# Earlier filling of the score stacks at start-up: order of the fill DMAs and their waits, of the Pool memsets, and of the first mask row on the Vector engine

A Trainium2 kernel in raw Bass, reviewed for correctness before it was run.

## The reference

~~~python
import numpy as np
import jax
import jax.numpy as jnp
def _softmax(x, axis=-1):
    return jax.nn.softmax(x, axis=axis)
def _gelu(x):
    return jax.nn.gelu(x, approximate=True)
def _silu(x):
    return jax.nn.silu(x)
def _sigmoid(x):
    return jax.nn.sigmoid(x)
def _layernorm(x, axis=-1, eps=1e-05):
    m = jnp.mean(x, axis=axis, keepdims=True)
    v = jnp.var(x, axis=axis, keepdims=True)
    return (x - m) / jnp.sqrt(v + eps)
def _scatter_add(tgt, idx, src, axis=0):
    return tgt.at[idx].add(src)
def _segment_sum(src, seg, n):
    return jax.ops.segment_sum(src, seg, n)
kernel_name = 'mk_cond_seq_d2_seqx_r4_060ba0'
def setup_inputs(seed: int=0):
    np.random.seed(seed)
    _w = jnp.asarray
    def _rec_inputs():
        import jax
        import jax.numpy as jnp
        _rk = jax.random.key(seed)
        x = 7.22e-05 + 1 * jax.random.normal(jax.random.fold_in(_rk, 1), (4, 512, 256), jnp.float32)
        _lenS = 512 - jax.random.randint(jax.random.fold_in(_rk, 7), (4,), 0, max(1, 512 // 4) + 1, jnp.int32)
        _lenS2 = 512 - jax.random.randint(jax.random.fold_in(_rk, 8), (4,), 0, max(1, 512 // 4) + 1, jnp.int32)
        cond_2048 = 0.00386106 + 1.00199 * jax.random.normal(jax.random.fold_in(_rk, 11), (4, 512), jnp.float32)
        _validS = jnp.arange(512)[None, :] < _lenS[:, None]
        _validS2 = jnp.arange(512)[None, :] < _lenS2[:, None]
        _causal = jnp.tril(jnp.ones((512, 512), dtype=bool))
        mask_BxS_ff1 = jnp.where(jnp.ones((4, 512), dtype=bool), 1.0, 0.0).astype(jnp.float32)
        mask_BxS_ik0 = jnp.where(jnp.broadcast_to(_validS[:, :], (4, 512)), 0, 1).astype(jnp.int32)
        return (x, cond_2048, mask_BxS_ff1, mask_BxS_ik0)
    x, cond_2048, mask_BxS_ff1, mask_BxS_ik0 = _rec_inputs()
    def _L0_cond_setup():
        import jax, jax.numpy as jnp
        import numpy as np
        B, T, D, H, TE = (8, 256, 256, 16, 512)
        LN_EPS = 1e-05
        def layer_norm(x, w, b):
            m = jnp.mean(x, axis=-1, keepdims=True)
            v = jnp.var(x, axis=-1, keepdims=True)
            return (x - m) / jnp.sqrt(v + LN_EPS) * w + b
        key = jax.random.key(seed)
        ks = jax.random.split(key, 8)
        s = lambda k, sh: jax.random.normal(k, sh, jnp.float32) * 0.02
        return dict(x=jax.random.normal(ks[0], (B, T, D), jnp.float32), emb=jax.random.normal(ks[1], (B, TE), jnp.float32), src_mask=jnp.ones((B, T), jnp.float32), norm_w=jnp.ones((D,), jnp.float32), norm_b=jnp.zeros((D,), jnp.float32), q_w=s(ks[2], (D, D)), q_b=jnp.zeros((D,), jnp.float32), k_w=s(ks[3], (D, D)), k_b=jnp.zeros((D,), jnp.float32), v_w=s(ks[4], (D, D)), v_b=jnp.zeros((D,), jnp.float32), emb_w=s(ks[5], (TE, 2 * D)), emb_b=jnp.zeros((2 * D,), jnp.float32), sb_norm_w=jnp.ones((D,), jnp.float32), sb_norm_b=jnp.zeros((D,), jnp.float32), out_w=s(ks[6], (D, D)), out_b=jnp.zeros((D,), jnp.float32))
    _L0_cond_all = _L0_cond_setup()
    _L0_cond_in = {k: v for k, v in _L0_cond_all.items() if k in ('norm_w', 'norm_b', 'q_w', 'q_b', 'k_w', 'k_b', 'v_w', 'v_b', 'emb_w', 'emb_b', 'sb_norm_w', 'sb_norm_b', 'out_w', 'out_b')}
    del _L0_cond_all
    def _L1_cond_setup():
        import jax, jax.numpy as jnp
        import numpy as np
        H = 16
        LN_EPS = 1e-05
        def _layernorm(x, scale, bias):
            mu = jnp.mean(x, axis=-1, keepdims=True)
            var = jnp.var(x, axis=-1, keepdims=True)
            return (x - mu) * jax.lax.rsqrt(var + LN_EPS) * scale + bias
        key = jax.random.key(seed)
        ks = jax.random.split(key, 8)
        B, T, D, E = (4, 1024, 256, 512)
        s = 0.02
        return {'x': jax.random.normal(ks[0], (B, T, D), jnp.float32), 'emb': jax.random.normal(ks[1], (B, E), jnp.float32), 'src_mask': jax.random.randint(ks[2], (B, T), 0, 2).astype(jnp.int32), 'norm_scale': jnp.ones((D,), jnp.float32), 'norm_bias': jnp.zeros((D,), jnp.float32), 'Wq': jax.random.normal(ks[3], (D, D), jnp.float32) * s, 'bq': jnp.zeros((D,), jnp.float32), 'Wk': jax.random.normal(ks[4], (D, D), jnp.float32) * s, 'bk': jnp.zeros((D,), jnp.float32), 'Wv': jax.random.normal(ks[5], (D, D), jnp.float32) * s, 'bv': jnp.zeros((D,), jnp.float32), 'film_emb_W': jax.random.normal(ks[6], (E, 2 * D), jnp.float32) * s, 'film_emb_b': jnp.zeros((2 * D,), jnp.float32), 'film_norm_scale': jnp.ones((D,), jnp.float32), 'film_norm_bias': jnp.zeros((D,), jnp.float32), 'film_out_W': jax.random.normal(ks[7], (D, D), jnp.float32) * s, 'film_out_b': jnp.zeros((D,), jnp.float32)}
    _L1_cond_all = _L1_cond_setup()
    _L1_cond_in = {k: v for k, v in _L1_cond_all.items() if k in ('norm_scale', 'norm_bias', 'Wq', 'bq', 'Wk', 'bk', 'Wv', 'bv', 'film_emb_W', 'film_emb_b', 'film_norm_scale', 'film_norm_bias', 'film_out_W', 'film_out_b')}
    del _L1_cond_all
    return {'x': x, 'cond_2048': cond_2048, 'mask_BxS_ff1': mask_BxS_ff1, 'mask_BxS_ik0': mask_BxS_ik0, 'L0_cond_norm_w': _L0_cond_in['norm_w'], 'L0_cond_norm_b': _L0_cond_in['norm_b'], 'L0_cond_q_w': _L0_cond_in['q_w'], 'L0_cond_q_b': _L0_cond_in['q_b'], 'L0_cond_k_w': _L0_cond_in['k_w'], 'L0_cond_k_b': _L0_cond_in['k_b'], 'L0_cond_v_w': _L0_cond_in['v_w'], 'L0_cond_v_b': _L0_cond_in['v_b'], 'L0_cond_emb_w': _L0_cond_in['emb_w'], 'L0_cond_emb_b': _L0_cond_in['emb_b'], 'L0_cond_sb_norm_w': _L0_cond_in['sb_norm_w'], 'L0_cond_sb_norm_b': _L0_cond_in['sb_norm_b'], 'L0_cond_out_w': _L0_cond_in['out_w'], 'L0_cond_out_b': _L0_cond_in['out_b'], 'L1_cond_norm_scale': _L1_cond_in['norm_scale'], 'L1_cond_norm_bias': _L1_cond_in['norm_bias'], 'L1_cond_Wq': _L1_cond_in['Wq'], 'L1_cond_bq': _L1_cond_in['bq'], 'L1_cond_Wk': _L1_cond_in['Wk'], 'L1_cond_bk': _L1_cond_in['bk'], 'L1_cond_Wv': _L1_cond_in['Wv'], 'L1_cond_bv': _L1_cond_in['bv'], 'L1_cond_film_emb_W': _L1_cond_in['film_emb_W'], 'L1_cond_film_emb_b': _L1_cond_in['film_emb_b'], 'L1_cond_film_norm_scale': _L1_cond_in['film_norm_scale'], 'L1_cond_film_norm_bias': _L1_cond_in['film_norm_bias'], 'L1_cond_film_out_W': _L1_cond_in['film_out_W'], 'L1_cond_film_out_b': _L1_cond_in['film_out_b']}
def reference(x, cond_2048, mask_BxS_ff1, mask_BxS_ik0, L0_cond_norm_w, L0_cond_norm_b, L0_cond_q_w, L0_cond_q_b, L0_cond_k_w, L0_cond_k_b, L0_cond_v_w, L0_cond_v_b, L0_cond_emb_w, L0_cond_emb_b, L0_cond_sb_norm_w, L0_cond_sb_norm_b, L0_cond_out_w, L0_cond_out_b, L1_cond_norm_scale, L1_cond_norm_bias, L1_cond_Wq, L1_cond_bq, L1_cond_Wk, L1_cond_bk, L1_cond_Wv, L1_cond_bv, L1_cond_film_emb_W, L1_cond_film_emb_b, L1_cond_film_norm_scale, L1_cond_film_norm_bias, L1_cond_film_out_W, L1_cond_film_out_b):
    import jax
    import jax.numpy as jnp
    def _L0_cond_ref(x, emb, src_mask, norm_w, norm_b, q_w, q_b, k_w, k_b, v_w, v_b, emb_w, emb_b, sb_norm_w, sb_norm_b, out_w, out_b):
        import jax, jax.numpy as jnp
        import numpy as np
        B, T, D, H, TE = (8, 256, 256, 16, 512)
        LN_EPS = 1e-05
        def layer_norm(x, w, b):
            m = jnp.mean(x, axis=-1, keepdims=True)
            v = jnp.var(x, axis=-1, keepdims=True)
            return (x - m) / jnp.sqrt(v + LN_EPS) * w + b
        Bx, Tx, Dx = x.shape
        xn = layer_norm(x, norm_w, norm_b)
        q = (xn @ q_w + q_b).reshape(Bx, Tx, H, -1)
        k = (xn @ k_w + k_b).reshape(Bx, Tx, H, -1)
        att = jnp.einsum('bnhl,bmhl->bnmh', q, k)
        mask = src_mask.reshape(Bx, 1, Tx, 1)
        att = att + (1.0 - mask) * -1000000.0
        att = jax.nn.softmax(att, axis=2)
        v = ((xn @ v_w + v_b) * src_mask[:, :, None]).reshape(Bx, Tx, H, -1)
        y = jnp.einsum('bnmh,bmhl->bnhl', att, v).reshape(Bx, Tx, Dx)
        e = jax.nn.silu(emb) @ emb_w + emb_b
        scale, shift = jnp.split(e[:, None, :], 2, axis=2)
        h = layer_norm(y, sb_norm_w, sb_norm_b) * (1.0 + scale) + shift
        h = jax.nn.silu(h) @ out_w + out_b
        return x + h
    def _L1_cond_ref(x, emb, src_mask, norm_scale, norm_bias, Wq, bq, Wk, bk, Wv, bv, film_emb_W, film_emb_b, film_norm_scale, film_norm_bias, film_out_W, film_out_b):
        import jax, jax.numpy as jnp
        import numpy as np
        H = 16
        LN_EPS = 1e-05
        def _layernorm(x, scale, bias):
            mu = jnp.mean(x, axis=-1, keepdims=True)
            var = jnp.var(x, axis=-1, keepdims=True)
            return (x - mu) * jax.lax.rsqrt(var + LN_EPS) * scale + bias
        B, T, D = x.shape
        dh = D // H
        xn = _layernorm(x, norm_scale, norm_bias)
        q = xn @ Wq + bq
        k = xn @ Wk + bk
        v = xn @ Wv + bv
        mask = (src_mask == 1)[:, :, None]
        k = jnp.where(mask, -jnp.inf, k)
        v = jnp.where(mask, 0.0, v)
        q = q.reshape(B, T, H, dh).transpose(0, 2, 1, 3)
        k = k.reshape(B, T, H, dh).transpose(0, 2, 1, 3)
        v = v.reshape(B, T, H, dh).transpose(0, 2, 1, 3)
        q = jax.nn.softmax(q, axis=-1)
        k = jax.nn.softmax(k, axis=2)
        attn = jnp.einsum('bhse,bhsd->bhed', k, v)
        y = jnp.einsum('bhtd,bhed->bhte', q, attn)
        y = y.transpose(0, 2, 1, 3).reshape(B, T, D)
        emb_out = jax.nn.silu(emb) @ film_emb_W + film_emb_b
        scale, shift = jnp.split(emb_out, 2, axis=-1)
        h = _layernorm(y, film_norm_scale, film_norm_bias) * (1.0 + scale[:, None, :]) + shift[:, None, :]
        h = jax.nn.silu(h) @ film_out_W + film_out_b
        return x + h
    x = _L0_cond_ref(x, cond_2048, mask_BxS_ff1, L0_cond_norm_w, L0_cond_norm_b, L0_cond_q_w, L0_cond_q_b, L0_cond_k_w, L0_cond_k_b, L0_cond_v_w, L0_cond_v_b, L0_cond_emb_w, L0_cond_emb_b, L0_cond_sb_norm_w, L0_cond_sb_norm_b, L0_cond_out_w, L0_cond_out_b)
    x = _L1_cond_ref(x, cond_2048, mask_BxS_ik0, L1_cond_norm_scale, L1_cond_norm_bias, L1_cond_Wq, L1_cond_bq, L1_cond_Wk, L1_cond_bk, L1_cond_Wv, L1_cond_bv, L1_cond_film_emb_W, L1_cond_film_emb_b, L1_cond_film_norm_scale, L1_cond_film_norm_bias, L1_cond_film_out_W, L1_cond_film_out_b)
    return x
_drawn_inputs = setup_inputs
def setup_inputs(seed=0):
    import zlib
    import numpy as np
    out = dict(_drawn_inputs(seed))
    spreads = {'L0_cond_norm_w': (1.0, 0.6),
     'L0_cond_norm_b': (0.0, 0.1),
     'L0_cond_q_b': (0.0, 0.8),
     'L0_cond_k_b': (0.0, 0.8),
     'L0_cond_v_b': (0.0, 0.1),
     'L0_cond_emb_b': (0.0, 0.1),
     'L0_cond_sb_norm_w': (1.0, 0.2),
     'L0_cond_sb_norm_b': (0.0, 0.303),
     'L0_cond_out_b': (0.0, 0.1),
     'L1_cond_norm_scale': (1.0, 0.2),
     'L1_cond_norm_bias': (0.0, 0.1),
     'L1_cond_bq': (0.0, 0.451),
     'L1_cond_bk': (0.0, 0.8),
     'L1_cond_bv': (0.0, 0.1),
     'L1_cond_film_emb_b': (0.0, 0.1),
     'L1_cond_film_norm_scale': (1.0, 0.2),
     'L1_cond_film_norm_bias': (0.0, 0.382),
     'L1_cond_film_out_b': (0.0, 0.1)}
    factors = {'L0_cond_q_w': 2.698, 'L1_cond_Wk': 3.318}
    for name, (base, spread) in spreads.items():
        noise = np.random.default_rng([zlib.crc32(name.encode()), seed]).standard_normal(out[name].shape)
        drawn = base * np.exp(spread * noise) if base else spread * noise
        out[name] = jnp.asarray(drawn.astype(out[name].dtype))
    for name, factor in factors.items():
        out[name] = (out[name] * factor).astype(out[name].dtype)
    return out
~~~

## The kernel before

This version passed the check below.

Parts that the change does not touch are left out, as marked.

~~~python
import concourse.bass as bass
from concourse import mybir
from contextlib import ExitStack
F32 = mybir.dt.float32
F32R = mybir.dt.float32r
BF16 = mybir.dt.bfloat16
I32 = mybir.dt.int32
ALU = mybir.AluOpType
ACT = mybir.ActivationFunctionType
AX = mybir.AxisListType
P = 128
LN_EPS = 1e-5
MASK_PENALTY = 1e6
HIDDEN_KEY = -1e30
RSQRT_GUESS = 1597463007.0
NEWTON_STEPS = 3
ROW_MASK = 64
ROW_MAX = 96
ROWS_SCORE = 96
ROWS_SHIFTED = 98
PLACES = {
    0: [[], [("v", 0)], [], [("ye", 3), ("v", 1)]],
# ... lines 23 to 38 left out
NEXT = ("zt", "qk", "ln_next", "ls_next", "z_next")
OWN = ("v", "c", "ye", "yt")
PREPARE = ("w_late", "film_rows", "film_turn", "bias_rows", "bias_turn")
NO_PRODUCT = ("w_late", "ye", "hi_a", "hi_c", "k1e", "k1n", "ls_a", "ls_b", "ls_c", "ls_next", "ln_a", "ln_b", "ln_c", "ln_next", "z_a", "z_b", "z_c", "z_next", "softmax_q")
WITH_PRODUCT = [piece for k in range(16) for place in PLACES[k] for piece in place if piece[0] not in NO_PRODUCT]
W_BANKS = 3
BANK = {piece: i % W_BANKS for some in (True, False)
        for i, piece in enumerate(piece for piece in WITH_PRODUCT if (piece[0] in PREPARE) == some)}
def film_seq_kernel(nc, x, cond_2048, mask_BxS_ff1, mask_BxS_ik0,
                    norm_w0, norm_b0, q_w0, q_b0, k_w0, k_b0, v_w0, v_b0, emb_w0, emb_b0,
# ... lines 49 to 51 left out
    B, T, D = x.shape
    E = cond_2048.shape[1]
    H, DH = 16, 16
    TT = T // P
    KC = D // P
    EC = E // P
    HG = 4
    G = H // HG
    PV_PLACE = 2
    M_BANKS = 5 - W_BANKS
    M_HEAD = 32
    LEAD = 6
    assert T == 512 and D == H * DH == 256 and B == 4 and 2 * D == E
    ctx = ExitStack()
    with ctx:
        def sb(name, shape, dt=F32, scope=ctx):
            return scope.enter_context(nc.sbuf_tensor(name, shape, dt))
        def sem(name):
            return ctx.enter_context(nc.semaphore(name))
# ... lines 71 to 88 left out
        mrow = sb("mrow", [1, T])
        mrow_hi = sb("mrow_hi", [1, T], F32R)
        mrow_lo = sb("mrow_lo", [1, T], F32R)
        zt_hi = sb("zt_hi", [P, KC, T], F32R)
        zt_lo = sb("zt_lo", [P, KC, T], F32R)
        qk_hi = sb("qk_hi", [P, 2, KC, T], F32R)
        qk_lo = sb("qk_lo", [P, 2, KC, T], F32R)
        v_aug = sb("v_aug", [P, TT, H * (DH + 1) + M_HEAD - DH - 1])
        probs = sb("probs", [P, 2, TT, T])
# ... lines 98 to 115 left out
        s_ps, m_ps, y_ps, w_ps = [
            [ctx.enter_context(nc.psum_tensor(f"{name}_ps{i}", [P, T], F32)) for i in range(count)]
            for name, count in (("s", 2), ("m", M_BANKS), ("y", 1), ("w", W_BANKS))]
        BANKS = [(bank, None) for bank in w_ps] + [(bank, "m_red") for bank in m_ps] + [
            (bank, "exp") for bank in s_ps]
        M_COUNT = H * TT
        M_BANK = [i % M_BANKS for i in range(M_COUNT - 1)] + [1]
        M_AGO = [next(a for a in range(1, M_COUNT) if M_BANK[i - a] == M_BANK[i]) for i in range(M_COUNT)]
        VW = DH + 1
# ... lines 125 to 130 left out
        cond_set, film_mm, film_set = sem("cond_set"), sem("film_mm"), sem("film_set")
        w_hi_set, w_lo_set, stack_set = sem("w_hi_set"), sem("w_lo_set"), sem("stack_set")
        PER = {}
        def batch_sem(name, per):
# ... lines 135 to 139 left out
        S = {name: batch_sem(name, per) for name, per in dict(
            x_in=16, mrow_in=16, mrow_shift=1, mrow_hi=1, mrow_lo=1, mcol=1, own=1, film_now=2,
            bn_next=12, newton_next=4 * NEWTON_STEPS + 1, z_next=4,
            bn_a=12, newton_a=4 * NEWTON_STEPS + 1, z_a=4,
            bn_b=12, newton_b=4 * NEWTON_STEPS + 1, z_b=4,
            bn_c=12, newton_c=4 * NEWTON_STEPS + 1, z_c=4,
            zt_mm=2, zt_hi=2, zt_lo=2, qk_mm=4, qk_hi=4, qk_lo=4, v_mm=2, v_set=4,
            m_mm=64, m_red=64, c_mm=4, c_hi=4, c_lo=4,
            s_mm=64, exp=64, pv=64, y_ev=4, yt_mm=4, y_rec=4, y_set=4,
# ... lines 149 to 156 left out
        c_in = [sem("c_in0"), sem("c_in1")]
        fill = [sem(f"fill{g}") for g in range(G)]
        early = ExitStack()
        wraw = sb("wraw", [P, 3, KC, D], F32, early)
# ... lines 161 to 167 left out
        early.close()
        qs, ks = [None] * G, [None] * G
        for g in reversed(range(G)):
            qs[g] = sb(f"q_stack{g}", [P, HG, T], F32R)
            ks[g] = sb(f"k_stack{g}", [P, HG, T], F32R)
        late = ExitStack()
        wraw_late = sb("wraw_late", [P, 5, KC, D], F32, late)
# ... lines 175 to 197 left out
        EB = 16
        CD = 24
        MC = 40
# ... lines 201 to 210 left out
        FILM_STEPS = 11
# ... lines 212 to 225 left out
        LAST_ONLY = [(name, n) for k in range(H) for place in PLACES[k] for name, n in place
                     if name not in NEXT + OWN + PREPARE or (name in ("ye", "yt") and n == G - 1)]
        TAIL_TURN = {}
# ... lines 229 to 231 left out
        START_TURN = {("zt", 0): 0, ("zt", 1): 1, ("qk", 0): 2, ("qk", 1): W_BANKS + M_BANKS,
# ... lines 233 to 238 left out
            return BANK[name, n]
        def bank_of(name, n, b, in_tail):
            return None if name in NO_PRODUCT else BANKS[turn_of(name, n, b, in_tail)][0]
        def batches(eng, step, prepared, tail):
            for k in range(H):
                step(0, k, True, False)
            prepared()
            with eng.Fori(1, B - 1) as b:
                for k in range(H):
                    step(b, k, False, False)
            for k in range(H):
                step(B - 1, k, False, True)
            tail(B - 1)
        @block.sync
        def _(sp):
            def words(ap):
                return ap.bitcast(F32)
            for i, v in enumerate((norm_w0, norm_b0, norm_w1, norm_b1)):
                sp.dma_start(nrows[KC * i:KC * i + KC, :], v.rearrange("(c p) -> c p", p=P)).then_inc(norm_in, 16)
            row = 0
            for v, n in ((film_w0, KC), (film_b0, KC), (film_w1, KC), (film_b1, KC), (emb_b0, EC), (emb_b1, EC)):
                sp.dma_start(vrows[row:row + n, :], v.rearrange("(c p) -> c p", p=P)).then_inc(vec_in, 16)
                row += n
            sp.dma_start(vrows[CD - 8:CD - 8 + B * EC, :], cond_2048.rearrange("b (k p) -> (b k) p", p=P)).then_inc(vec_in, 16)
            sp.dma_start(vrows[MC - 8:MC - 8 + B * TT, :], mask_BxS_ff1.rearrange("b (t p) -> (b t) p", p=P)).then_inc(vec_in, 16)
            sp.dma_start(hrows_i[:, :], mask_BxS_ik0.rearrange("b (t p) -> (b t) p", p=P)).then_inc(vec_in, 16)
            sp.dma_start(wraw[:, V0, :, :], v_w0.rearrange("(c p) n -> p c n", p=P)).then_inc(wv_in, 16)
            for i, w in enumerate((k_w1, q_w1, v_w1, out_w0, out_w1)):
                sp.dma_start(wraw_late[:, i, :, :], w.rearrange("(c p) n -> p c n", p=P)).then_inc(w_late_in, 16)
            for i, w in enumerate((emb_w0, emb_w1)):
                sp.dma_start(embw[:, i, :, :], w.rearrange("(c p) n -> p c n", p=P)).then_inc(emb_in, 16)
            for i, v in enumerate((out_b0, out_b1)):
                sp.dma_start(outb[:, i, :], v.rearrange("(a n) -> a n", a=1).broadcast_to([P, D])).then_inc(outb_in, 16)
            def fill_group(b, g):
                mc, part = g // 2, slice(64 * (g % 2), 64 * (g % 2) + 64)
                for stack, i, order in ((qs[g], 0, (qk_hi, qk_hi, qk_lo, qk_lo)),
                                        (ks[g], 1, (qk_hi, qk_lo, qk_hi, qk_lo))):
                    for r, src in enumerate(order):
                        sp.dma_start(words(stack[DH * r:DH * r + DH, :, :]), words(src[part, i, mc, :]))\
                          .then_inc(fill[g], 16)
                for r, src in enumerate((mrow_hi, mrow_lo)):
                    sp.dma_start(words(ks[g][ROW_MASK + r:ROW_MASK + r + 1, :, :]),
                                 words(src[:, :]).unsqueeze(1).broadcast_to([1, HG, T])).then_inc(fill[g], 16)
            def shift_rows(b, g):
                sp.wait_ge(S["c_lo"], at("c_lo", b, g + 1))
                for r, src in enumerate((crow_hi, crow_lo)):
                    dst = qs[g][ROW_MAX + r:ROW_MAX + r + 1, :, :]
                    sp.dma_start(words(dst).rearrange("a h (t p) -> a (h t) p", p=P), words(src[:, :]))\
                      .then_inc(c_in[g % 2], 16)
            def step(b, k, first, last):
                if k in (0, 7, 9, 13) and not (last and k > 0):
                    h = k + LEAD
                    sp.wait_ge(S["m_red"], at("m_red", b, TT * h + 1))
                    if first and k == 0:
                        sp.wait_ge(stack_set, 12)
                    fill_group(*{0: (b, 3), 7: (b + 1, 0), 9: (b + 1, 1), 13: (b + 1, 2)}[k])
                if k in (2, 6, 10):
                    shift_rows(b, (k + 2) // 4)
                if not last and k == 14:
                    shift_rows(b + 1, 0)
            sp.wait_ge(S["mrow_lo"], 1)
            for g in range(3):
                sp.wait_ge(stack_set, 3 * g + 3)
                sp.wait_ge(S["qk_lo"], 2 * (g // 2) + 2)
                fill_group(0, g)
            shift_rows(0, 0)
            def tail(b):
                sp.wait_ge(S["stored"], at("stored", b + 1, 16))
            batches(sp, step, lambda: None, tail)
        def newton_fused(dve, which, name, b):
            t = ln[which]
            s, done = S[name], 0
            def after(ins, count=1):
                nonlocal done
                done += count
                ins.then_inc(s, count)
                dve.wait_ge(s, at(name, b, done))
            for _ in range(NEWTON_STEPS):
                after(dve.tensor_tensor(t["t"][:, :], t["y"][:, :], t["y"][:, :], ALU.mult))
                after(dve.tensor_tensor(t["t"][:, :], t["t"][:, :], t["nhalf"][:, :], ALU.mult))
                after(dve.scalar_tensor_tensor(t["y"][:, :], t["t"][:, :], 1.5, t["y"][:, :],
                                               ALU.add, ALU.mult), 2)
            dve.tensor_tensor(t["shift"][:, :], t["nmean"][:, :], t["y"][:, :], ALU.mult).then_inc(s, 1)
        def newton(pool, which, name, b):
            t = ln[which]
            s, done = S[name], 0
            def after(ins):
                nonlocal done
                done += 1
                ins.then_inc(s, 1)
                pool.wait_ge(s, at(name, b, done))
            for _ in range(NEWTON_STEPS):
                after(pool.tensor_tensor(t["t"][:, :], t["y"][:, :], t["y"][:, :], ALU.mult))
                after(pool.tensor_tensor(t["t"][:, :], t["t"][:, :], t["nhalf"][:, :], ALU.mult))
                after(pool.tensor_tensor(t["t"][:, :], t["t"][:, :], three_halves[:, :], ALU.add))
                after(pool.tensor_tensor(t["y"][:, :], t["y"][:, :], t["t"][:, :], ALU.mult))
            pool.tensor_tensor(t["shift"][:, :], t["nmean"][:, :], t["y"][:, :], ALU.mult).then_inc(s, 1)
        NEWTON = 4 * NEWTON_STEPS + 1
        STATS = TT + 8
        LN_OF = {"next": ("next", x_in, x_in), "a": ("last", y0, zn), "b": ("last", x_res, zn),
                 "c": ("last", yk, zn)}
        @block.gpsimd
        def _(pool):
            pool.memset(ident[:, :], 0.0).then_inc(ident_set, 1)
            pool.wait_ge(ident_set, 1)
            pool.affine_select(out=ident[:, :], in_=ident[:, :], compare_op=ALU.not_equal, fill=1.0,
                               base=0, pattern=[[-1, P]], channel_multiplier=1).then_inc(ident_set, 1)
            for i, v in enumerate((q_b0, k_b0, v_b0)):
                pool.dma_start(brow[:, i, :], v.rearrange("(a n) -> a n", a=1)).then_inc(bias_in, 16)
            def piece(name, n, b, in_tail=False):
                if name.startswith("ls_"):
                    which = name[3:]
                    pool.wait_ge(S[f"bn_{which}"], at(f"bn_{which}", b, STATS))
                    if not in_tail:
                        newton(pool, LN_OF[which][0], f"newton_{which}", b)
                if name == "z_a":
                    pool.wait_ge(S["res_in"], at("res_in", b, 16))
                    if isinstance(b, int) and b == 0:
                        pool.wait_ge(outb_in, 32)
                    pool.tensor_tensor(x_res[:, :, :], x_res[:, :, :],
                                       outb[:, 0:1, :].broadcast_to([P, TT, D]), ALU.add)\
                        .then_inc(S["res_b"], 1)
                if name == "z_b":
                    pool.wait_ge(S["z_b"], at("z_b", b, 4))
                    pool.tensor_tensor(x_res[:, :, :], x_res[:, :, :],
                                       outb[:, 1:2, :].broadcast_to([P, TT, D]), ALU.add)\
                        .then_inc(S["res_c"], 1)
                if name in ("hi_a", "hi_c") and not in_tail:
                    f = "f" + name[-1]
                    pool.wait_ge(S[f + "_hi"], at(f + "_hi", b, n + 1))
                    pool.tensor_tensor(at_lo[:, n, :], film_h[:, n, :], at_hi[:, n, :].bitcast(F32),
                                       ALU.subtract).then_inc(S[f + "_lo"], 1)
            def step(b, k, first, last):
                for place in range(4):
                    for name, n, bb in pieces(k, place, b, first, last):
                        piece(name, n, bb)
            def tail(b):
                for name, n in LAST_ONLY:
                    piece(name, n, b, True)
            def stack_rows(g):
                for i, (rows, value) in enumerate(((qs[g][ROW_MASK:ROW_MAX, :, :], 1.0),
                                                   (ks[g][ROW_MASK:ROW_MAX, :, :], 0.0),
                                                   (ks[g][ROW_MAX:ROWS_SHIFTED, :, :], 1.0))):
                    pool.memset(rows.bitcast(F32), value).then_inc(stack_set, 1)
                    pool.wait_ge(stack_set, 3 * g + i + 1)
            pool.wait_ge(ones_set, 2)
            piece("ls_next", 0, 0)
            pool.memset(v_aug[:, :, :], 1.0).then_inc(const_set, 1)
            pool.memset(blocks[:, :], 1.0).then_inc(const_set, 1)
            for i, v in enumerate((k_b1, q_b1, v_b1)):
                pool.dma_start(brow_late[:, i, :], v.rearrange("(a n) -> a n", a=1)).then_inc(bias_late_in, 16)
            pool.wait_ge(const_set, 2)
            stack_rows(0)
            stack_rows(1)
            bview = blocks[:, :].rearrange("p (n e) -> p n e", e=DH)
            pool.affine_select(out=bview, in_=bview, compare_op=ALU.is_ge, fill=0.0,
                               base=0, pattern=[[-DH, P // DH], [0, DH]], channel_multiplier=1).then_inc(const_set, 1)
            pool.wait_ge(const_set, 3)
            pool.affine_select(out=bview, in_=bview, compare_op=ALU.is_ge, fill=0.0,
                               base=DH - 1, pattern=[[DH, P // DH], [0, DH]], channel_multiplier=-1).then_inc(const_set, 1)
            pool.wait_ge(const_set, 4)
            pool.wait_ge(w_lo_set, 6)
            pool.wait_ge(bias_set, 5)
            pool.wait_ge(cols_set, 3)
            stack_rows(2)
            stack_rows(3)
            batches(pool, step, lambda: None, tail)
        @block.scalar
        def _(act):
            act.dma_start(x_in[:, :, :], tiles(x[0])).then_inc(S["x_in"], 16)
            for i, w in enumerate((q_w0, k_w0)):
                act.dma_start(wraw[:, i, :, :], w.rearrange("(c p) n -> p c n", p=P)).then_inc(wqk_in, 16)
            act.dma_start(mrow[:, :], mask_BxS_ff1[0:1, :]).then_inc(S["mrow_in"], 16)
            def weight_hi(w):
                for c in range(KC):
                    if w in (O0, O1):
                        act.activation(wh[:, w, c, :], raw(w, c), ACT.Copy).then_inc(w_hi_set, 1)
                    else:
                        act.activation(wh[:, w, c, :], raw(w, c), ACT.Copy, scale=scale_col(w, c)).then_inc(w_hi_set, 1)
            def piece(name, n, b, in_tail=False):
                w_now = bank_of(name, n, b, in_tail)
                if name == "zt":
                    if n == 0 and not (isinstance(b, int) and b == 0):
                        act.wait_ge(S["v_mm"], at("v_mm", b - 1, 2))
                    act.wait_ge(S["zt_mm"], at("zt_mm", b, n + 1))
                    act.activation(zt_hi[:, n, :], w_now[:, :], ACT.Copy).then_inc(S["zt_hi"], 1)
                elif name == "qk":
                    mc, i = n // 2, n % 2
                    if i == 0 and not (isinstance(b, int) and b == 0):
                        act.wait_ge(fill[2 * mc], 160 * b)
                        act.wait_ge(fill[2 * mc + 1], 160 * b)
                    act.wait_ge(S["qk_mm"], at("qk_mm", b, n + 1))
                    act.activation(qk_hi[:, i, mc, :], w_now[:, :], ACT.Identity,
                                   bias=bias_cols[:, 2 * i + mc:2 * i + mc + 1]).then_inc(S["qk_hi"], 1)
                elif name == "v":
                    act.wait_ge(S["v_mm"], at("v_mm", b, n + 1))
# ... lines 435 to 473 left out
                elif name in ("z_a", "z_b", "z_c", "z_next"):
                    which = name[2:]
                    scratch, src, dst = LN_OF[which]
                    t = ln[scratch]
                    act.wait_ge(S[f"newton_{which}"], at(f"newton_{which}", b, NEWTON))
                    for i in range(TT):
                        act.activation(dst[:, i, :], src[:, i, :], ACT.Identity, scale=t["y"][:, i:i + 1],
                                       bias=t["shift"][:, i:i + 1]).then_inc(S[f"z_{which}"], 1)
                elif name == "k1n":
# ... lines 483 to 502 left out
            def load_mask(b):
                if not isinstance(b, int) or b > 0:
                    act.wait_ge(fill[G - 1], 160 * b)
                act.dma_start(mrow[:, :], mask_BxS_ff1[bass.ds(b, 1), :]).then_inc(S["mrow_in"], 16)
            def load_last(b):
                act.wait_ge(S["stored"], at("stored", b, 16))
                act.dma_start(x_res[:, :, :], tiles(x[b])).then_inc(S["res_in"], 16)
                act.dma_start(hide[:, :].bitcast(I32), mask_BxS_ik0[bass.ds(b, 1), :].broadcast_to([P, T])).then_inc(S["hide_in"], 16)
            def store(b):
                act.wait_ge(S["oc_set"], at("oc_set", b, 2))
# ... lines 513 to 532 left out
            def tail(b):
                for name, n in LAST_ONLY:
                    piece(name, n, b, True)
                    if name == "ye":
                        load_last(b)
# ... lines 538 to 559 left out
        def _(dve):
            nm = nc.vector
            def statistics(which, b, part, wait=None):
                scratch, src, _ = LN_OF[which]
                t = ln[scratch]
                s, name, done = S[f"bn_{which}"], f"bn_{which}", 0 if part == 0 else TT
# ... lines 566 to 571 left out
                if part == 0:
                    for i in range(TT):
                        wait(i)
                        then(dve.bn_stats(t["stats"][:, i, :], src[:, i, :]))
                    return
                settled()
# ... lines 578 to 624 left out
            weight_lo(K0)
            def piece(name, n, b, in_tail=False):
                w_now = bank_of(name, n, b, in_tail)
                if name.startswith("ln_"):
# ... lines 629 to 640 left out
                elif name in ("z_a", "z_b"):
                    if name == "z_a":
                        dve.tensor_copy(film_now[:, :, 0, :].unsqueeze(3), film_s[:, :, :, bass.ds(b, 1)]).then_inc(S["film_now"], 1)
                        dve.tensor_copy(film_now[:, :, 1, :].unsqueeze(3), film_t[:, :, :, bass.ds(b, 1)]).then_inc(S["film_now"], 1)
                        dve.tensor_copy(own_now[:, :], own_key[:, bass.ds(b * TT, TT)]).then_inc(S["own"], 1)
                    else:
# ... lines 647 to 653 left out
                elif name == "qk":
                    mc, i = n // 2, n % 2
                    dve.wait_ge(S["qk_hi"], at("qk_hi", b, n + 1))
                    dve.scalar_tensor_tensor(qk_lo[:, i, mc, :], w_now[:, :],
                                             bias_cols[:, 2 * i + mc:2 * i + mc + 1],
                                             qk_hi[:, i, mc, :].bitcast(F32), ALU.add, ALU.subtract)\
                       .then_inc(S["qk_lo"], 1)
                elif name == "c":
                    dve.wait_ge(S["c_mm"], at("c_mm", b, n + 1))
# ... lines 663 to 669 left out
                elif name == "yt":
# ... lines 671 to 676 left out
                    dve.tensor_tensor(dst, heads[:, :, :, 0:DH],
                                      recip[:, :].rearrange("p (t h) -> p t h", h=HG).unsqueeze(3)
                                      .broadcast_to([P, TT, HG, DH]), ALU.mult).then_inc(S["y_set"], 1)
                elif name in ("film_a", "film_c"):
                    f = "f" + name[-1]
# ... lines 682 to 698 left out
                elif name == "k1":
# ... lines 700 to 703 left out
                    dve.wait_ge(S["k1_b"], at("k1_b", b, n + 1))
                    dve.tensor_reduce(k1max[:, n:n + 1], k1[:, n, :], AX.X, ALU.max, negate=True)\
                       .then_inc(S["k1_max"], 1)
                elif name == "qv":
# ... lines 708 to 711 left out
                    dve.tensor_tensor(q1[:, n, :].rearrange("p (h d) -> p h d", h=H), qv,
                                      q1max[:, n, :].unsqueeze(2).broadcast_to([P, H, DH]), ALU.subtract)\
                       .then_inc(S["q1_sub"], 1)
                elif name == "w_late":
# ... lines 716 to 719 left out
                elif name == "film_turn":
                    dve.wait_ge(film_mm, 3)
                    dve.tensor_tensor(emb_e[:, :, :, :, :].rearrange("p l w c b -> p (l w c) b"),
                                      w_now[:, 0:32].rearrange("p (f b) -> p f b", b=B),
                                      cols[:, EB:EB + 2 * EC].unsqueeze(2).broadcast_to([P, 2 * EC, B]),
                                      ALU.add).then_inc(film_set, 1)
                    dve.wait_ge(film_set, 3)
                    for l in range(2):
# ... lines 728 to 730 left out
                        dve.tensor_tensor(film_s[:, l, :, :], emb_p[:, l, :, :],
                                          fcols[:, l, 0, :].unsqueeze(2).broadcast_to([P, KC, B]), ALU.mult)\
                           .then_inc(film_set, 1)
                        dve.tensor_tensor(emb_q[:, l, :, :], emb_p[:, l, :, :],
                                          fcols[:, l, 1, :].unsqueeze(2).broadcast_to([P, KC, B]), ALU.mult)\
                           .then_inc(film_set, 1)
                        dve.wait_ge(film_set, 6 + 4 * l)
# ... lines 738 to 760 left out
                elif name == "attn":
                    dve.wait_ge(S["at_mm"], at("at_mm", b, 1))
                    dve.tensor_tensor(attn[:, :, :], w_now[:, 0:KC * P].rearrange("p (c e) -> p c e", c=KC),
                                      blocks[:, :].unsqueeze(1).broadcast_to([P, KC, P]), ALU.mult)\
                       .then_inc(S["at_set"], 1)
                elif name == "y1":
                    dve.wait_ge(S["y1_mm"], at("y1_mm", b, n + 1))
                    dve.wait_ge(S["q1_rec"], at("q1_rec", b, 1))
                    for t in (2 * n, 2 * n + 1):
                        dve.tensor_tensor(yk[:, t, :].rearrange("p (h d) -> p h d", h=H),
                                          w_now[:, D * (t % 2):D * (t % 2) + D].rearrange("p (h d) -> p h d", h=H),
                                          q1rec[:, H * t:H * t + H].unsqueeze(2).broadcast_to([P, H, DH]),
                                          ALU.mult).then_inc(S["y1_set"], 1)
                elif name == "out_c":
# ... lines 775 to 777 left out
                    dve.tensor_tensor(xr, w_now[:, :], xr, ALU.add).then_inc(S["oc_set"], 1)
            def mask_row(b):
                dve.wait_ge(S["mrow_in"], at("mrow_in", b, 16))
                dve.tensor_scalar(mrow[:, :], mrow[:, :], -1.0, MASK_PENALTY, ALU.add, ALU.mult)\
                   .then_inc(S["mrow_shift"], 1)
                dve.wait_ge(S["mrow_shift"], at("mrow_shift", b, 1))
                dve.tensor_copy(mrow_hi[:, :], mrow[:, :]).then_inc(S["mrow_hi"], 1)
                dve.wait_ge(S["mrow_hi"], at("mrow_hi", b, 1))
                dve.tensor_tensor(mrow_lo[:, :], mrow[:, :], mrow_hi[:, :].bitcast(F32), ALU.subtract)\
                   .then_inc(S["mrow_lo"], 1)
            def mask_cols(b):
                dve.wait_ge(cols_set, 3)
                if not (isinstance(b, int) and b == 0):
                    dve.wait_ge(S["v_set"], at("v_set", b - 1, 4))
                dve.tensor_copy(mcol_now[:, :], cols[:, bass.ds(b * TT + MC, TT)]).then_inc(S["mcol"], 1)
            def maximum(b, h, t):
                g, j = h // HG, h % HG
                if j == 0 and t == 0 and not (isinstance(b, int) and G * b + g < 2):
                    dve.wait_ge(S["c_mm"], at("c_mm", b, g - 1))
                dve.wait_ge(S["m_mm"], at("m_mm", b, TT * h + t + 1))
                dve.tensor_reduce(negmax[:, g % 2, TT * j + t:TT * j + t + 1], m_ps[M_BANK[TT * h + t]][:, :], AX.X,
                                  ALU.max, negate=True).then_inc(S["m_red"], 1)
            def step(b, k, first, last):
                for place in range(TT):
                    if not (last and k + LEAD >= H):
                        maximum(b + (k + LEAD) // H, (k + LEAD) % H, place)
                    before = (k, place - 1) if place > 0 else (k - 1, TT - 1)
                    if before[0] >= 0:
                        for name, n, bb in pieces(*before, b, first, last):
                            piece(name, n, bb)
            def full_step(b, k, first, last):
                if k == 0:
                    mask_cols(b)
                step(b, k, first, last)
                if k == 3 and not last:
                    mask_row(b + 1)
            def tail(b):
                for name, n in LAST_ONLY:
                    piece(name, n, b, True)
            dve.wait_ge(bias_mm, 1)
            dve.wait_ge(perm_set, 4)
            bp = bperm[:, :, :].rearrange("a w d -> a (w d)")
            dve.tensor_tensor(bp, m_ps[0][0:1, :], bp, ALU.add).then_inc(bias_set, 1)
            piece("zt", 0, 0)
            piece("zt", 1, 0)
            dve.wait_ge(bias_mm, 2)
            dve.tensor_copy(bias_cols[:, 0:4], m_ps[1][:, 0:4]).then_inc(bias_set, 1)
            mask_row(0)
            for n in range(4):
                piece("qk", n, 0)
            dve.wait_ge(vec_in, 16 * 9)
            dve.tensor_scalar(hrows[:, :], hrows_i[:, :], 1.0, None, ALU.is_equal).then_inc(hid_rows, 1)
            dve.wait_ge(bias_mm, 3)
            split_bias(slice(0, D), brow[:, 2, :], m_ps[0][0:1, 0:D], 2)
            weight_lo(V0)
            dve.wait_ge(cols_mm, 3)
            dve.tensor_copy(cols[:, 8:56], y_ps[0][:, 8:56]).then_inc(cols_set, 1)
            dve.tensor_scalar(own_key[:, :], y_ps[0][:, 56:56 + B * TT], -1.0, 1.0, ALU.mult, ALU.add)\
               .then_inc(cols_set, 1)
            dve.wait_ge(cond_set, 1)
            dve.tensor_scalar(cond_h[:, :], cols[:, CD:CD + B * EC], 0.5, None, ALU.mult).then_inc(cond_set, 1)
            dve.wait_ge(cond_set, 2)
            dve.scalar_tensor_tensor(cond_s[:, :], cond_t[:, :], 1.0, cond_h[:, :], ALU.add, ALU.mult)\
               .then_inc(cond_set, 1)
            for h in range(LEAD):
                for t in range(TT):
                    maximum(0, h, t)
                if h == HG:
                    piece("c", 0, 0)
            def prepared():
                dve.wait_ge(bias_mm, 6)
                dve.wait_ge(film_mm, 3)
            batches(dve, full_step, prepared, tail)
        @block.tensor
        def _(pe):
            free = [None] * len(BANKS)
            def split_product(dst, lhs, rhs, extra=None, stop_all=True):
                terms = [(a, c, b2) for c in range(KC) for a, b2 in ((0, 0), (0, 1), (1, 0))]
                for i, (a, c, b2) in enumerate(terms):
                    ins = pe.matmul(dst, lhs[a](c), rhs[b2](c), start=(i == 0),
                                    stop=(i == len(terms) - 1 and extra is None))
                if extra is not None:
                    for i, row in enumerate((bias_hi, bias_lo)):
                        ins = pe.matmul(dst, ones_row[:, :], row[:, extra], start=False, stop=(i == 1))
                return ins
            def shift_product(dst, nb, w_of):
# ... lines 864 to 868 left out
            def tokens(hi, lo, t=None):
                s = slice(0, T) if t is None else slice(P * t, P * t + P)
                return [lambda c: hi[:, c, s], lambda c: lo[:, c, s]]
            def turn(dst, src, c, blocks_of, arrived=None):
                for t in range(TT):
                    if arrived is not None:
                        pe.wait_ge(*arrived(t))
                    ins = pe.transpose(dst[:, P * t:P * t + P], blocks_of(src, t, c), ident[:, :])
                return ins
            token_block = lambda src, t, c: src[:, t, P * c:P * c + P]
            feature_block = lambda src, t, c: src[:, c, P * t:P * t + P]
            def piece(name, n, b, in_tail=False):
                if name in NO_PRODUCT:
                    return
# ... lines 883 to 891 left out
                elif name == "qk":
                    mc, i = n // 2, n % 2
                    if n == 0:
                        pe.wait_ge(S["zt_hi"], at("zt_hi", b, 2))
                        pe.wait_ge(S["zt_lo"], at("zt_lo", b, 2))
                    split_product(w_now[:, :], weights((Q0, K0)[i], slice(P * mc, P * mc + P)),
                                  tokens(zt_hi, zt_lo)).then_inc(S["qk_mm"], 1)
                    give("qk_lo", b, n + 1)
                elif name == "v":
                    if isinstance(b, int) and b == 0:
# ... lines 902 to 961 left out
                elif name == "y1":
# ... lines 963 to 965 left out
                    for t in (2 * n, 2 * n + 1):
                        for c in range(KC):
                            o = D * (t % 2) + P * c
                            ins = pe.matmul(w_now[:, o:o + P], q1t[:, c, P * t:P * t + P], attn[:, c, :],
                                            start=True, stop=True)
                    ins.then_inc(S["y1_mm"], 1)
                    give("y1_set", b, 2 * n + 2)
# ... lines 973 to 1004 left out
            def maxima_scores(b, h, t):
                g, j = h // HG, h % HG
                if t == 0 and j == 0:
                    pe.wait_ge(fill[h // HG], 160 * (b + 1))
                i = TT * h + t
                if not (isinstance(b, int) and M_COUNT * b + i < M_AGO[i]):
                    pe.wait_ge(S["m_red"], at("m_red", b, i - M_AGO[i] + 1))
                pe.matmul(m_ps[M_BANK[TT * h + t]][:, :], qs[g][0:ROWS_SCORE, j, P * t:P * t + P],
                          ks[g][0:ROWS_SCORE, j, :], start=True, stop=True).then_inc(S["m_mm"], 1)
            def scores(b, k, j):
                g, c = k // TT, k % TT
                if c == 0 and j == 0:
                    pe.wait_ge(c_in[g % 2], 32 * (2 * b + g // 2 + 1))
                if not (isinstance(b, int) and 64 * b + HG * k + j < 2):
                    pe.wait_ge(S["exp"], at("exp", b, HG * k + j - 1))
                pe.matmul(s_ps[j % 2][:, :], ks[g][0:ROWS_SHIFTED, j, P * c:P * c + P],
                          qs[g][0:ROWS_SHIFTED, j, :], start=True, stop=True).then_inc(S["s_mm"], 1)
            def products(b, k):
                g, c = k // TT, k % TT
# ... lines 1024 to 1046 left out
            def tail(b):
                products(b, H - 1)
                for i, (_, reader) in enumerate(BANKS):
                    if reader is not None:
                        free[i] = (S[reader], at(reader, b, H * TT))
# ... lines 1052 to 1088 left out
_NAMES = ['x', 'cond_2048', 'mask_BxS_ff1', 'mask_BxS_ik0'] + [
# ... lines 1090 to 1093 left out
def kernel(**inputs):
# ... lines 1095 to 1100 left out
    for name in _NAMES:
        a = _np.ascontiguousarray(inputs[name])
        arrays[f"in_{name}"] = a
        args.append(nc.dram_tensor(f"in_{name}", a.shape, _mybir.dt.from_np(a.dtype), kind="ExternalInput").ap())
    result = nc.dram_tensor("out_0", inputs['x'].shape, _mybir.dt.float32, kind="ExternalOutput").ap()
# ... lines 1106 to 1109 left out
~~~

## The change

The change lets the first score stacks fill sooner, so that the first batch's maxima can begin earlier. Group 0's mask rows are copied as soon as the mask and the cleared stack rows exist, and its query rows no longer wait for the key product of the same feature half. To feed this, the Pool engine clears group 0's stack rows before it sets `v_aug` and `blocks`, and the Vector engine prepares batch 0's mask row before it waits for `bias_mm`. The fills of later batches keep their waits and only change the order of their DMAs.

~~~diff
--- before.py
+++ after.py
@@ -268,18 +268,23 @@
             for i, w in enumerate((emb_w0, emb_w1)):
                 sp.dma_start(embw[:, i, :, :], w.rearrange("(c p) n -> p c n", p=P)).then_inc(emb_in, 16)
             for i, v in enumerate((out_b0, out_b1)):
                 sp.dma_start(outb[:, i, :], v.rearrange("(a n) -> a n", a=1).broadcast_to([P, D])).then_inc(outb_in, 16)
-            def fill_group(b, g):
+            def fill_group(b, g, at_start=False):
                 mc, part = g // 2, slice(64 * (g % 2), 64 * (g % 2) + 64)
+                if at_start:
+                    sp.wait_ge(stack_set, 3 * g + 3)
+                    sp.wait_ge(S["mrow_lo"], 1)
+                for r, src in enumerate((mrow_hi, mrow_lo)):
+                    sp.dma_start(words(ks[g][ROW_MASK + r:ROW_MASK + r + 1, :, :]),
+                                 words(src[:, :]).unsqueeze(1).broadcast_to([1, HG, T])).then_inc(fill[g], 16)
                 for stack, i, order in ((qs[g], 0, (qk_hi, qk_hi, qk_lo, qk_lo)),
                                         (ks[g], 1, (qk_hi, qk_lo, qk_hi, qk_lo))):
+                    if at_start:
+                        sp.wait_ge(S["qk_lo"], 2 * mc + i + 1)
                     for r, src in enumerate(order):
                         sp.dma_start(words(stack[DH * r:DH * r + DH, :, :]), words(src[part, i, mc, :]))\
                           .then_inc(fill[g], 16)
-                for r, src in enumerate((mrow_hi, mrow_lo)):
-                    sp.dma_start(words(ks[g][ROW_MASK + r:ROW_MASK + r + 1, :, :]),
-                                 words(src[:, :]).unsqueeze(1).broadcast_to([1, HG, T])).then_inc(fill[g], 16)
             def shift_rows(b, g):
                 sp.wait_ge(S["c_lo"], at("c_lo", b, g + 1))
                 for r, src in enumerate((crow_hi, crow_lo)):
                     dst = qs[g][ROW_MAX + r:ROW_MAX + r + 1, :, :]
@@ -295,13 +300,10 @@
                 if k in (2, 6, 10):
                     shift_rows(b, (k + 2) // 4)
                 if not last and k == 14:
                     shift_rows(b + 1, 0)
-            sp.wait_ge(S["mrow_lo"], 1)
             for g in range(3):
-                sp.wait_ge(stack_set, 3 * g + 3)
-                sp.wait_ge(S["qk_lo"], 2 * (g // 2) + 2)
-                fill_group(0, g)
+                fill_group(0, g, True)
             shift_rows(0, 0)
             def tail(b):
                 sp.wait_ge(S["stored"], at("stored", b + 1, 16))
             batches(sp, step, lambda: None, tail)
@@ -382,14 +384,14 @@
                     pool.memset(rows.bitcast(F32), value).then_inc(stack_set, 1)
                     pool.wait_ge(stack_set, 3 * g + i + 1)
             pool.wait_ge(ones_set, 2)
             piece("ls_next", 0, 0)
+            stack_rows(0)
             pool.memset(v_aug[:, :, :], 1.0).then_inc(const_set, 1)
             pool.memset(blocks[:, :], 1.0).then_inc(const_set, 1)
             for i, v in enumerate((k_b1, q_b1, v_b1)):
                 pool.dma_start(brow_late[:, i, :], v.rearrange("(a n) -> a n", a=1)).then_inc(bias_late_in, 16)
             pool.wait_ge(const_set, 2)
-            stack_rows(0)
             stack_rows(1)
             bview = blocks[:, :].rearrange("p (n e) -> p n e", e=DH)
             pool.affine_select(out=bview, in_=bview, compare_op=ALU.is_ge, fill=0.0,
                                base=0, pattern=[[-DH, P // DH], [0, DH]], channel_multiplier=1).then_inc(const_set, 1)
@@ -813,17 +815,17 @@
                     mask_row(b + 1)
             def tail(b):
                 for name, n in LAST_ONLY:
                     piece(name, n, b, True)
+            mask_row(0)
             dve.wait_ge(bias_mm, 1)
             dve.wait_ge(perm_set, 4)
             bp = bperm[:, :, :].rearrange("a w d -> a (w d)")
             dve.tensor_tensor(bp, m_ps[0][0:1, :], bp, ALU.add).then_inc(bias_set, 1)
             piece("zt", 0, 0)
             piece("zt", 1, 0)
             dve.wait_ge(bias_mm, 2)
             dve.tensor_copy(bias_cols[:, 0:4], m_ps[1][:, 0:4]).then_inc(bias_set, 1)
-            mask_row(0)
             for n in range(4):
                 piece("qk", n, 0)
             dve.wait_ge(vec_in, 16 * 9)
             dve.tensor_scalar(hrows[:, :], hrows_i[:, :], 1.0, None, ALU.is_equal).then_inc(hid_rows, 1)
~~~

## The check

The check is the build for the chip, then a run in the instruction-level simulator with its race detector on. The run must end, and the outputs must be finite and agree with the reference within bounds. The ways it can end:

A. it passes
B. a data race: two accesses to the same memory (SBUF, PSUM or DRAM) that nothing orders, a PSUM bank conflict among them
C. a semaphore race: a wait that different increments can meet, or an increment or clear that is not ordered with a wait and can change what the wait sees
D. deadlock or hang: instructions wait on each other for ever, whether the build finds the cycle, the simulator stops, or the run times out
E. NaN or inf turns up in an output or on the way
F. wrong values: finite, but they differ from the reference by more than the check allows
G. a read of memory that was never written or still holds another tile's data, or an access out of bounds
H. the build refuses the kernel: no space, an operand or instruction that the hardware rules do not allow, or a check of the builder such as low-precision accumulation
I. the chip stops the program with an error

## The review, before the run

**Query and key rows in the first fill (least trusted).** The single wait `2 * (g // 2) + 2` becomes `sp.wait_ge(S["qk_lo"], 2 * mc + i + 1)`. The Vector engine runs `for n in range(4): piece("qk", n, 0)` with `mc, i = n // 2, n % 2`, so slice (i, mc) is increment 2·mc+i+1.
- For g=0 and g=1 the waits are 1 for q and 2 for k. For g=2 they are 3 and 4.
- The `qk_hi` half is covered too, because each `qk_lo` instruction first waits `S["qk_hi"]` at n+1.
- While SP copies slice (0, mc), ScalarE and VectorE may write slice (1, mc). Those are other bytes of `qk_hi` and `qk_lo`.

**Group 3 and later batches.** These call `fill_group` without `at_start`. SP has already passed `qk_lo` ≥ 4 (g=2, k stack) and `mrow_lo` ≥ 1, and `stack_set` 12 is still waited on at k=0. Later fills had no wait between their DMAs before and have none now. They write disjoint rows (0–63 and 64–65), so the new order cannot matter.

**Mask rows.** `mrow_lo` is computed after VectorE waits for `mrow_hi`, so `mrow_lo` ≥ 1 covers both sources. The destination `ks[g]` rows 64–65 lie inside the zero memset of rows 64–95. The wait `stack_set` ≥ 3g+3 (3, 6, 9) puts the copy after that memset.

**Counts on `fill[g]`.** There are two mask, four q and four k DMAs of 16 each, which is 160 as before. Every wait is at a multiple of 160. The DMA skill page says only the full count proves the data landed, and no wait uses a partial count.

**Shared SBUF.** The stacks are allocated after `early.close()`, in reversed order at 8 KiB per tensor per partition. Groups 3 and 2 take the first 32 KiB and group 0 starts 48 KiB in.
- `wraw` is 6 KiB. The rest of the early scope is not shown, but the waits `w_lo_set` 6, `bias_set` 5 and `cols_set` 3 still stand before `stack_rows(2)`.
- `stack_rows(0)` had no extra wait on another engine at its old place; `const_set` 2 is Pool's own.
- Group 2's earlier q copy still follows `stack_set` 9, hence those Pool waits.

**Ordering that `stack_set` 3 used to imply.** It no longer implies that `v_aug` and `blocks` are set. `stack_set` 6 still does, since `stack_rows(1)` follows `pool.wait_ge(const_set, 2)`. With LEAD = 6, the head maxima on VectorE reach h=4 and 5, whose scores need `fill[1]`, before the batch steps that hold the first `v` piece. PE's prologue is hidden, but the chain through `fill[1]` should survive even if ScalarE has no direct wait on `const_set`.

**VectorE reorder.** `mask_row(0)` depends only on `mrow_in`, fed by an unconditional `act.dma_start(mrow…)` at the head of ScalarE's program, so no cycle appears.
- Its three instructions chain through `mrow_shift` and `mrow_hi`, which the Vector skill page requires for a read after a write on the same engine.
- Removing it from between the `bias_cols` copy and `piece("qk", 0, 0)` removes self-waits there. The `qk` piece waits `qk_hi`, whose ScalarE instruction itself reads `bias_cols` and so had to wait for that copy already.
- `mrow` is overwritten for batch 1 only after `fill[G - 1]` ≥ 160.

**Deadlock.** `stack_rows(0)` waits only on Pool's own increments 1, 2, 3. For the start-up fills SP needs only `stack_set`, `mrow_lo` and `qk_lo`, none of which depends on a group 0 fill. For g=2, Pool's waits are met by VectorE work that precedes its first `maximum`.

**Numerics, shapes and build.** Values, access patterns, tile sizes and start partitions (64 and 96) are unchanged.

The remaining doubt is in the hidden prologues: a setup wait that leaned on the old order, or an early tensor reaching group 0.

A 91%, B 4%, C 1%, D 2%, E 0.5%, F 0.5%, G 0.5%, H 0.4%, I 0.1%

Forecast: A

## The result

The version failed with a data race.

~~~text
RaceCondition: Serialization hazard (Pool instruction with Q7 core 4 writing SBUF partitions 64-79 then Pool instruction with Q7 core 0 writing SBUF partitions 64-79): the earlier instruction is Pool instruction #23 and engine Pool is only synchronized with Pool instructions through #22 when the current instruction issues; two Q7 cores both reading, or both writing, the same 16 SBUF partitions at the same time can corrupt data and hang the Pool engine (seen on trn2 hardware). Make the Pool engine wait for the earlier instruction's completion before it issues the current one.
Earlier instruction:
I-321 :  PL TensorTensor wait:S[newton_next]>=12 out=[dt.float32@shift_next_set:[[4, 128], [1, 4]]] in=[dt.float32@nmean_next_set:[[4, 128], [1, 4]], dt.float32@rstd_next_set:[[4, 128], [1, 4]]] op=AluOpType.mult  update:S[newton_next]++1
Current instruction:
I-322 :  PL Memset out=[dt.float32@q_stack0_set+131072:[[2048, 32], [1, 2048]]] mode=Const constant=1065353216  update:S[stack_set]++1
~~~

## The repair

A later version passed the same check. Against the failing version:

~~~diff
--- before.py
+++ after.py
@@ -379,18 +379,19 @@
                     piece(name, n, b, True)
             def stack_rows(g):
                 for i, (rows, value) in enumerate(((qs[g][ROW_MASK:ROW_MAX, :, :], 1.0),
                                                    (ks[g][ROW_MASK:ROW_MAX, :, :], 0.0),
                                                    (ks[g][ROW_MAX:ROWS_SHIFTED, :, :], 1.0))):
                     pool.memset(rows.bitcast(F32), value).then_inc(stack_set, 1)
                     pool.wait_ge(stack_set, 3 * g + i + 1)
             pool.wait_ge(ones_set, 2)
             piece("ls_next", 0, 0)
+            pool.wait_ge(S["newton_next"], NEWTON)
             stack_rows(0)
             pool.memset(v_aug[:, :, :], 1.0).then_inc(const_set, 1)
             pool.memset(blocks[:, :], 1.0).then_inc(const_set, 1)
             for i, v in enumerate((k_b1, q_b1, v_b1)):
                 pool.dma_start(brow_late[:, i, :], v.rearrange("(a n) -> a n", a=1)).then_inc(bias_late_in, 16)
             pool.wait_ge(const_set, 2)
             stack_rows(1)
             bview = blocks[:, :].rearrange("p (n e) -> p n e", e=DH)
             pool.affine_select(out=bview, in_=bview, compare_op=ALU.is_ge, fill=0.0,
~~~

## Why

The fault is a missing wait of the Pool engine on itself, opened by moving `stack_rows(0)`.

**The lines.** In the failing version Pool runs `piece("ls_next", 0, 0)` and then `stack_rows(0)` with nothing between them. The piece calls `newton`. Its helper `after` makes Pool wait after each of the four instructions of a step, so three steps give 3 × 4 = 12 waited increments. The last instruction, `pool.tensor_tensor(t["shift"][:, :], …).then_inc(s, 1)`, stands outside `after`. It makes increment 13, and Pool does not wait for it.

**The message.** The earlier instruction, I-321, carries `wait:S[newton_next]>=12` and writes `shift_next_set`, so it is that thirteenth instruction. The current one, I-322, writes `q_stack0_set+131072` in rows of 2048 elements. 131072 / 2048 = 64, and the count is 32, so it writes partitions 64–95. The constant 1065353216 is 0x3F800000, which is 1.0 as fp32. It is the first memset of `stack_rows(0)`, on `qs[g][ROW_MASK:ROW_MAX, :, :]`.

The two write different tensors, so no byte is written twice. The checker objects to the cores. The tensor product covers all 128 partitions, and core 4 writes partitions 64–79. The memset starts at partition 64, and for it the message names core 0 as the writer of 64–79. Pool is synchronized only through instruction #22, and the product is #23. Core 0 may therefore finish its share of the product and begin the memset while core 4 is still writing its own share.

The Trainium skill, in the GPSIMD Engine Reference, says that consecutive Pool instructions are no barrier between the Q7 cores, and that a core starts the next instruction once its own share of the last is done.

**Why the old order passed.** There the `v_aug` and `blocks` memsets came first, followed by `pool.wait_ge(const_set, 2)`. Both begin at partition 0 and cover every partition, so each core presumably stays on the same partitions as in the product. That wait holds Pool until both memsets are complete on all eight cores. The unwaited product before them is then finished too, if each core takes its instructions in order. That reading is inferred; what the evidence shows is that the old version passed.

**The repair.** One line is added: `pool.wait_ge(S["newton_next"], NEWTON)` before `stack_rows(0)`. `NEWTON` is 4 × 3 + 1 = 13, exactly the increment of the shift product in the first batch. Pool now issues the memset only after the product has completed on all its cores. This is the ordering the message asks for, so it cures the hazard and does not merely silence the check. It cannot hang, because the awaited instruction is Pool's own and stands earlier.

No further wait is needed after `stack_rows(0)`, since each of its memsets is already followed by a wait on `stack_set`. `stack_rows(1)` still follows `const_set` 2.

**What is unrelated.** The new order of the fill DMAs, the finer `qk_lo` waits and the earlier `mask_row(0)` all stay in the version that passed, so they are not at fault.

**Not settled.** Putting `stack_rows(0)` back after the `const_set` wait while keeping the other edits is not among the runs shown. How far the overlap would really reach on hardware is not shown.

## On a chip

It may do harm on a chip: the tool message says that two Q7 cores writing the same 16 partitions at the same time can corrupt data and hang the Pool engine, and that this was seen on trn2 hardware. The GPSIMD page supports the overlap, since the cores do not wait for each other between instructions, but it describes stale reads and not this pair of writes. Whether this kernel would actually hit the window is not shown.

## The review in hindsight

The step that went wrong is: "`stack_rows(0)` had no extra wait on another engine at its old place; `const_set` 2 is Pool's own." The sentence is true as it stands, but the review treated a wait of Pool on its own semaphore as ordering nothing that program order does not already order. The review applied the self-wait rule to VectorE's mask row, but did not apply it to Pool.

The lost wait could have been seen in the shown code. `newton` ends with an instruction outside `after`, so Pool leaves `piece("ls_next", 0, 0)` with one product unwaited. `stack_rows` waits after every single memset, although the first two write different tensors, which suggests that the author wanted Pool to be idle between them. The moved call lost the `pool.wait_ge(const_set, 2)` that had separated it from the product.

The review noted "start partitions (64 and 96) are unchanged" and passed on, but a start at 64 next to an instruction that starts at 0 is what puts two cores on the same partitions. The exact mapping of core 0 to partitions 64–79 is stated by the tool message; the GPSIMD page, which assigns 64–79 to core 4 for ordinary compute, would not have given it, and its rule speaks of reads and not of two writes to different tensors. The doubt was finally placed in the hidden prologues, while the cause stood in printed lines.

## What to carry to other kernels

When a Pool instruction is moved, list the Pool instructions that are still unwaited at its new place; a wait of Pool on an earlier Pool instruction's completion is real ordering between the eight Q7 cores. Look hardest where the start partitions differ, such as a full-height operation followed by one that starts at partition 64, because the two can then be served by different cores on the same partitions even when their tensors are different. Helpers that wait after every instruction except the last leave one in flight for whatever comes next.
